# Two layers of cross-attention with routed mixture-of-experts feed-forward blocks

A Trainium2 kernel in Tile, and a series of changes to it. Each change is traced through the code, then its result is given.

The kernel runs two layers over four batches of 512 tokens; in layer 0, Python generators (`front`, `attend`, `perceive`, `choose`, `remember`) are advanced in rounds by `together`, which fixes the order in which their instructions are written. There the tensor engine does transposes and matmuls into three PSUM pools (`psT` with two slots, `pm` and `po` with three each), and the scalar and vector engines evacuate the results, which GpSimd helps to combine. `Dispatch` ranks tokens per expert and sends their rows to DRAM, and the expert tiles are then loaded, run through the feed-forward weights and gathered back. Dependencies, semaphores and slot reuse are generated from tile accesses, tiles of one tag take their slots in the order of their first writes, and `tc.manual_schedule` fixes the order of four engines over the opening of layer 0.

## The inputs

The reference program's inputs, by name, type and shape:

~~~text
x: float32 [4, 512, 256]
ctx_1024: float32 [4, 512, 256]
L0_xattn_W_diff: float32 [256, 256]
L0_xattn_b_diff: float32 [256]
L0_xattn_ln_g: float32 [256]
L0_xattn_ln_b: float32 [256]
L0_xattn_W1: float32 [1024, 256]
L0_xattn_b1: float32 [1024]
L0_xattn_W2: float32 [256, 1024]
L0_xattn_b2: float32 [256]
L0_ffn_W_in: float32 [256, 256]
L0_ffn_b_in: float32 [256]
L0_ffn_W_gate: float32 [256, 8]
L0_ffn_b_gate: float32 [8]
L0_ffn_W1: float32 [8, 256, 1024]
L0_ffn_b1: float32 [8, 1024]
L0_ffn_W2: float32 [8, 1024, 256]
L0_ffn_b2: float32 [8, 256]
L0_ffn_W_out: float32 [256, 256]
L0_ffn_b_out: float32 [256]
L1_xattn_Wq: float32 [256, 256]
L1_xattn_bq: float32 [256]
L1_xattn_Wk: float32 [256, 256]
L1_xattn_bk: float32 [256]
L1_xattn_Wv: float32 [256, 256]
L1_xattn_bv: float32 [256]
L1_xattn_Wo: float32 [256, 256]
L1_xattn_bo: float32 [256]
L1_ffn_w_red: float32 [256, 16]
L1_ffn_wg: float32 [8, 16]
L1_ffn_W1: float32 [8, 256, 512]
L1_ffn_b1: float32 [8, 512]
L1_ffn_W2: float32 [8, 512, 256]
L1_ffn_b2: float32 [8, 256]
~~~

## The kernel

This version passes the check below. Parts that the changes do not touch are left out, as marked.

~~~python
from contextlib import ExitStack
from itertools import chain
import numpy as np
import concourse.bacc as bacc
import concourse.bass as bass
import concourse.tile as tile
from concourse import mybir
from concourse._compat import with_exitstack
from concourse.bass import ts
from concourse.bass_utils import run_bass_kernel_spmd
from concourse.masks import make_identity
F32 = mybir.dt.float32
AF = mybir.ActivationFunctionType
ALU = mybir.AluOpType
AX = mybir.AxisListType
I32 = mybir.dt.int32
B, S, D = 4, 512, 256
P = 128
NT = S // P
NC = D // P
HD = 1024
NE = 8
H1 = 512
HEADS, DH = 16, 16
NG = 4
RED = 16
LN_EPS = 1e-5
P_EPS = 1e-8
N = B * S
CAP = N
ROW = D + 1
TT = 256
TILES0 = (2 * N + NE * (TT - 1)) // TT
TILES1 = (N + NE * (TT - 1)) // TT
NOWHERE = 1 << 20
@with_exitstack
def xattn_ffn_kernel(ctx: ExitStack, tc: tile.TileContext, a: dict, out: bass.AP):
    nc = tc.nc
    const = ctx.enter_context(tc.tile_pool(name="const", bufs=1))
    wpool = ctx.enter_context(tc.tile_pool(name="weights", bufs=2))
    small = ctx.enter_context(tc.tile_pool(name="small", bufs=3))
    xtp = ctx.enter_context(tc.tile_pool(name="xnT", bufs=2))
    psT = ctx.enter_context(tc.tile_pool(name="psT", bufs=2, space=bass.MemoryType.PSUM))
    fp0 = ctx.enter_context(tc.tile_pool(name="f0", bufs=1))
    layer0 = ExitStack()
    cpool = layer0.enter_context(tc.tile_pool(name="context", bufs=1))
    xs, cs = [], []
    def load_batch(b):
        xb = const.tile([P, NT, D], F32, tag=f"x{b}", name=f"x{b}")
        cb = cpool.tile([P, NT, D + 2], F32, tag=f"c{b}", name=f"c{b}")
        nc.sync.dma_start(xb, a["x"][b].rearrange("(p t) d -> p t d", t=NT))
        nc.sync.dma_start(cb[:, :, 0:D], a["ctx_1024"][b].rearrange("(p t) d -> p t d", t=NT))
        nc.gpsimd.memset(cb[:, :, D : D + 2], 1.0)
        xs.append(xb)
        cs.append(cb)
    load_batch(0)
    ident = const.tile([P, P], F32, tag="ident", name="ident")
    make_identity(nc, ident)
    halved = const.tile([P, NT], F32, tag="halved", name="halved")
    nc.gpsimd.memset(halved, -0.5)
    def rows(name, n=D):
        w = const.tile([P, NC, n], F32, tag=name, name=name)
        nc.sync.dma_start(w, a[name].rearrange("(c p) n -> p c n", p=P))
        return w
    def columns(name):
        w = const.tile(list(a[name].shape), F32, tag=name, name=name)
        nc.sync.dma_start(w, a[name])
        return w
    def spread_row(name, n=D):
        w = const.tile([P, n], F32, tag=name, name=name)
        nc.sync.dma_start(w, a[name].partition_broadcast(P))
        return w
    def packed(name):
        padded = wpool.tile([P, NC, HEADS, 32], F32, tag="w2", name=f"{name}_in")
        w = const.tile([P, NC, HEADS, DH], F32, tag=name, name=name)
        nc.sync.dma_start(padded, a[name].rearrange("(c p) (h r) -> p c h r", p=P, r=32))
        def pack():
            for c in range(NC):
                nc.gpsimd.tensor_copy(w[:, c, :, :], padded[:, c, :, 1 : 1 + DH])
        return w.rearrange("p c h d -> p c (h d)"), pack
    def packed_column(name):
        w = const.tile([P, NC], F32, tag=name, name=name)
        for hd in range(HEADS):
            c, r = divmod(hd * DH, P)
            g, j = divmod(hd, 4)
            nc.sync.dma_start(w[r : r + DH, c : c + 1], a[name][32 * j + 1 : 32 * j + 1 + DH, g : g + 1])
        return w
    def load_w1(ap, n):
        w = wpool.tile([P, NC, n], F32, tag="w1", name="w1")
        nc.sync.dma_start(w, ap.rearrange("(c p) n -> p c n", p=P))
        return w
    def load_w2(ap, n):
        w = wpool.tile([P, n // P, D], F32, tag="w2", name="w2")
        nc.sync.dma_start(w, ap.rearrange("(k p) n -> p k n", p=P))
        return w
# ... lines 96 to 104 left out
    w_in = const.tile([P, NC, D + NE], F32, tag="w_in", name="w_in")
# ... lines 106 to 110 left out
    def load_later():
        w_out, b_out = rows("L0_ffn_W_out"), spread_row("L0_ffn_b_out")
        (wq, pack), bo = packed("Wq_pad"), spread_row("L1_xattn_bo")
        pack()
        bq = packed_column("bq_pad")
        wo = const.tile([P, NC, D], F32, tag="wo", name="wo")
        for hd in range(HEADS):
            c, r = divmod(hd * DH, P)
            nc.sync.dma_start(wo[r : r + DH, c, :], a["Wo_pad"][32 * hd + 1 : 32 * hd + 1 + DH, :])
        w_red, wg = rows("L1_ffn_w_red", RED), columns("L1_ffn_wg")
        return w_out, b_out, wq, bo, bq, wo, w_red, wg
    before = const.tile([P, P], F32, tag="before", name="before")
    ones = const.tile([P, P], F32, tag="ones", name="ones")
    region = const.tile([P, NT, NE], F32, tag="region", name="region")
    full = const.tile([P, NE, CAP // TT], F32, tag="full", name="full")
    number = const.tile([P, TILES0, NE], F32, tag="number", name="number")
    falling = const.tile([P, NT, NE], F32, tag="falling", name="falling")
    nowhere = const.tile([P, ROW], F32, tag="nowhere", name="nowhere")
    def constants():
        nc.gpsimd.memset(nowhere[:, 0:D], 0.0)
        nc.gpsimd.iota(
            nowhere[:, D:ROW].bitcast(I32), pattern=[[0, 1]], base=NOWHERE, channel_multiplier=0
        )
        nc.gpsimd.memset(before, 1.0)
        nc.gpsimd.affine_select(
            before, before, pattern=[[1, P]], compare_op=ALU.is_gt, fill=0.0, base=0, channel_multiplier=-1
        )
        nc.gpsimd.memset(ones, 1.0)
        for e in range(NE):
            nc.gpsimd.memset(falling[:, :, e : e + 1], float(NE - e))
            nc.gpsimd.memset(region[:, :, e : e + 1], float(e * CAP))
        for j in range(CAP // TT):
            nc.gpsimd.memset(full[:, :, j : j + 1], float(j * TT))
        for i in range(TILES0):
            nc.gpsimd.memset(number[:, i, :], float(i))
    sent = [tc.dram_tile([(NE + 1) * CAP, ROW], F32, name=f"sent{layer}") for layer in range(2)]
    came = [tc.dram_tile([picks * N, D], F32, name=f"came{layer}") for layer, picks in enumerate((2, 1))]
    PIECES = 16
    def clear(layer):
        n = (NE + 1) * CAP // PIECES
        for i in range(PIECES):
            piece = nc.sync.dma_start(
                sent[layer][i * n : (i + 1) * n, :].rearrange("(p r) w -> p r w", p=P),
                nowhere.unsqueeze(1).to_broadcast([P, n // P, ROW]),
            )
            tc.keep_in_program_order(piece)
            yield
    keys = [tc.dram_tile([D, S], F32, name=f"keys{b}") for b in range(B)]
    values = [tc.dram_tile([P, NT * D], F32, name=f"values{b}") for b in range(B)]
    def pad(n):
        for _ in range(n):
            yield
    def over(v, n):
        return v.unsqueeze(2).to_broadcast([P, v.shape[1], n])
    def per_token(v, n=NT):
        return v.unsqueeze(1).to_broadcast([P, n, v.shape[1]])
    def normalize(dst, src, engine=None):
        n = src.shape[1]
        stats = small.tile([P, n, nc.vector.BN_STATS_DIM], F32, tag="stats", name="stats")
        mv = small.tile([P, n, nc.vector.BN_AGGR_DIM], F32, tag="mv", name="mv")
        var = small.tile([P, n], F32, tag="var", name="var")
        rstd = small.tile([P, n], F32, tag="rstd", name="rstd")
        for t in range(n):
            nc.vector.bn_stats(stats[:, t, :], src[:, t, 0:D])
            nc.vector.bn_aggr(mv[:, t, :], stats[:, t, :])
        nc.vector.tensor_scalar(var, mv[:, :, 1], LN_EPS, None, ALU.add)
        nc.gpsimd.tensor_tensor(rstd, var, halved[:, 0:n], ALU.pow)
        for t in range(n):
            (engine or nc.vector).tensor_scalar(
                dst[:, t, 0:D], src[:, t, 0:D], mv[:, t, 0:1], rstd[:, t : t + 1], ALU.subtract, ALU.mult
            )
    def transposed(dst, src, finish=None):
        for c in range(NC):
            ps = psT.tile([P, S], F32, tag="psT", name="psTr")
            for t in range(NT):
                nc.tensor.transpose(ps[:, ts(t, P)], src[:, t, ts(c, P)], ident)
            if finish is not None:
                finish(dst[:, c, :], ps, c)
            elif c % 2:
                nc.scalar.copy(dst[:, c, :], ps)
            else:
                nc.vector.tensor_copy(dst[:, c, :], ps)
    def first_max(lg, ones, k):
        n = lg.shape[1]
        m = small.tile([P, n], F32, tag=f"fm_m{k}", name=f"fm_m{k}")
        key = small.tile([P, n, NE], F32, tag=f"fm_k{k}", name=f"fm_k{k}")
        top = small.tile([P, n], F32, tag=f"fm_t{k}", name=f"fm_t{k}")
        nc.vector.tensor_reduce(m, lg, AX.X, ALU.max)
        nc.vector.tensor_tensor(key, lg, over(m, NE), ALU.is_equal)
        nc.vector.tensor_tensor(key, key, falling[:, 0:n, :], ALU.mult)
        nc.vector.tensor_reduce(top, key, AX.X, ALU.max)
        nc.vector.tensor_tensor(ones[:, :, k, :], key, over(top, NE), ALU.is_equal)
        return m
    class Dispatch:
        def __init__(self, layer, pool):
            self.layer, self.pool, self.group = layer, pool, f"send{layer}"
            self.seen = pool.tile([P, NT + 1, NE], F32, tag="seen0", name="seen0")
            nc.vector.memset(self.seen[:, 0, :], 0.0)
        def rows_of(self, b, picks, pool):
            self.rows = []
            for k in range(picks):
                r = pool.tile([P, NT, ROW], F32, tag=f"rows{k}", name=f"rows{k}", bufs=1)
                nc.gpsimd.iota(
                    r[:, :, D:ROW].bitcast(I32), pattern=[[1, NT], [0, 1]], base=k * N + b * S, channel_multiplier=NT
                )
                self.rows.append(r)
            return self.rows
        def send(self, b, tts, chosen, psum, tag):
# ... lines 219 to 222 left out
            if picks == 2:
                both = small.tile([P, n, NE], F32, tag="both", name="both")
# ... lines 225 to 227 left out
            rank = psum.tile([P, n, NE], F32, tag=tag, name="rank")
            nc.tensor.matmul(rank, before, both, start=True, stop=False)
            nc.tensor.matmul(rank, ones, seen[:, these, :], start=False, stop=True)
            place = small.tile([P, n, NE], F32, tag="place", name="place")
            mine = small.tile([P, n, picks, NE], F32, tag="mine", name="mine")
            at = small.tile([P, n, picks], F32, tag="at", name="at")
            slot = pool.tile([P, n, picks], I32, tag="slot", name="slot", bufs=2)
# ... lines 235 to 250 left out
            if tts[-1] == NT - 1:
                nxt = pool.tile([P, NT + 1, NE], F32, tag=f"seen{(b + 1) % 2}", name=f"seen{b + 1}")
                nc.vector.tensor_copy(nxt[:, 0, :], seen[:, NT, :])
                self.seen = nxt
        def plan(self, psum, tag):
            pool = self.pool
            pn = psum.tile([P, NE], F32, tag=tag, name="pn")
            nc.tensor.matmul(pn, ones, self.seen[:, 0, :], start=True, stop=True)
            n = small.tile([P, NE], F32, tag="n", name="n")
            nc.vector.tensor_copy(n, pn)
            more = small.tile([P, NE, CAP // TT], F32, tag="more", name="more")
            nc.vector.tensor_tensor(more, over(n, CAP // TT), full, ALU.is_gt)
            count = small.tile([P, NE], F32, tag="count", name="count")
            nc.vector.tensor_reduce(count, more, AX.X, ALU.add)
            end = small.tile([P, NE], F32, tag="end", name="end")
            nc.vector.tensor_tensor_scan(end, ones[:, 0:NE], count, 0.0, ALU.mult, ALU.add)
            past = small.tile([P, TILES0, NE], F32, tag="past", name="past")
            e = small.tile([P, TILES0], F32, tag="e_of", name="e_of")
            first = small.tile([P, TILES0], F32, tag="first", name="first")
# ... lines 270 to 280 left out
            total = pool.tile([P, 1], I32, tag="total_i", name="total_i")
            nc.vector.tensor_copy(total, end[:, NE - 1 : NE])
            self.total = nc.values_load(total[0:1, 0:1], min_val=0, max_val=TILES0)
            self.row = pool.tile([P, TILES0], I32, tag="row_i", name="row_i")
            self.expert = pool.tile([P, TILES0], I32, tag="expert_i", name="expert_i")
            nc.vector.tensor_copy(self.row, first)
            nc.vector.tensor_copy(self.expert, e)
        def tiles(self, n_tiles, usual, n, w1_all, w2_all, b1_all, b2_all, func, tp, midp, pm_pool, po_pool, also):
            def load(i):
                e = nc.sync.value_load(self.expert[0:1, i : i + 1], min_val=0, max_val=NE - 1)
                row = nc.sync.value_load(self.row[0:1, i : i + 1], min_val=0, max_val=NE * CAP)
                rows = tp.tile([P, TT // P, ROW], F32, tag="rows", name="rows")
                nc.sync.dma_start(rows, sent[self.layer][bass.ds(row, TT), :].rearrange("(s p) w -> p s w", p=P))
                w1 = load_w1(w1_all[bass.ds(e, 1)].rearrange("o d n -> (o d) n"), n)
                w2 = load_w2(w2_all[bass.ds(e, 1)].rearrange("o k d -> (o k) d"), n)
                b1 = tp.tile([P, n // P], F32, tag="b1", name="b1")
                nc.sync.dma_start(b1, b1_all[:, bass.ds(e * (n // P), n // P)])
                b2 = tp.tile([P, D], F32, tag="b2", name="b2")
                nc.sync.dma_start(b2, b2_all[bass.ds(e, 1), :].to_broadcast([P, D]))
                return rows, w1, w2, b1, b2
            def turn(rows):
                ps = psT.tile([P, NC, TT // P, P], F32, tag="psT", name="psIn")
                for u in range(TT // P):
                    for c in range(NC):
                        nc.tensor.transpose(ps[:, c, u, :], rows[:, u, ts(c, P)], ident)
                inT = tp.tile([P, NC, TT], F32, tag="inT", name="inT")
                nc.vector.tensor_copy(inT, ps.rearrange("p c u n -> p c (u n)"))
                return inT
            def give(rows, w2, b2, mid):
                y = tp.tile([P, TT // P, D], F32, tag="y", name="y")
                def take(u, po):
                    nc.vector.tensor_tensor(y[:, u, :], po, b2, ALU.add)
                    i = nc.gpsimd.indirect_dma_start(
# ... lines 314 to 323 left out
            def run(first, last):
                rows, w1, w2, b1, b2 = load(first)
                inT = turn(rows)
                for i in range(first, last):
                    mid = hidden(w1, n, inT, b1, func, midp, pm_pool)
                    now = rows, w2, b2, mid
                    if i + 1 < last:
                        rows, w1, w2, b1, b2 = load(i + 1)
                        inT = turn(rows)
                    give(*now)
                    next(also, None)
# ... lines 335 to 337 left out
    def hidden(w1, n, inT, bias, func, midp, psum):
        m = inT.shape[2]
        mid = midp.tile([P, n // P, m], F32, tag="mid", name="mid")
        for k in range(n // P):
            pm = psum.tile([P, m], F32, tag="pm", name="pm")
            for c in range(NC):
                nc.tensor.matmul(pm, w1[:, c, ts(k, P)], inT[:, c, :], start=c == 0, stop=c == NC - 1)
            if func == AF.Relu and k % 2:
                nc.vector.tensor_scalar(mid[:, k, :], pm, bias[:, k : k + 1], 0.0, ALU.add, ALU.max)
            else:
                nc.scalar.activation(mid[:, k, :], pm, func, bias=bias[:, k : k + 1])
        return mid
    def project(mid, w2, psum, use):
        n = mid.shape[1]
        for t in range(mid.shape[2] // P):
            po = psum.tile([P, D], F32, tag="po", name="po")
            for k in range(n):
                nc.tensor.matmul(po, mid[:, k, ts(t, P)], w2[:, k, :], start=k == 0, stop=k == n - 1)
            use(t, po)
    def probabilities(p, log, src):
        s = small.tile([P, NT], F32, tag="pr_s", name="pr_s")
        r = small.tile([P, NT], F32, tag="pr_r", name="pr_r")
        nc.scalar.activation(p, src, AF.Tanh)
        yield
        nc.vector.tensor_scalar(p, p, 0.499, 0.5, ALU.mult, ALU.add)
        nc.vector.tensor_reduce(s, p, AX.X, ALU.add)
        nc.vector.tensor_scalar(s, s, P_EPS, None, ALU.add)
        nc.vector.reciprocal(r, s)
        for t in range(NT):
            nc.vector.tensor_scalar(p[:, t, :], p[:, t, :], r[:, t : t + 1], P_EPS, ALU.mult, ALU.max)
        yield
        nc.scalar.activation(log, p, AF.Ln)
        yield
    def negated(dst, ps, c):
        if c % 2:
            nc.scalar.mul(dst, ps, -1.0)
        else:
            nc.vector.tensor_scalar(dst, ps, -1.0, None, ALU.mult)
    def affine(dst, ps, c):
        nc.vector.tensor_scalar(dst, ps, ln_g_col[:, c : c + 1], ln_b_col[:, c : c + 1], ALU.mult, ALU.add)
    with tc.tile_pool(name="l0a", bufs=2) as lp, tc.tile_pool(name="l0tmp", bufs=2) as tp, tc.tile_pool(
        name="l0mid", bufs=1
    ) as midp, tc.tile_pool(
        name="l0p_m", bufs=3, space=bass.MemoryType.PSUM
    ) as pm_pool, tc.tile_pool(name="l0p_o", bufs=3, space=bass.MemoryType.PSUM) as po_pool:
        qs, ps_, logs, fs = {}, {}, {}, {}
        def front(b):
            xb, cb = xs[b], cs[b]
            q = qs[b] = lp.tile([P, NT, D], F32, tag="q", name=f"q{b}")
            qp = ps_[b] = tp.tile([P, NT, D], F32, tag="qp", name="qp")
            ql = logs[b] = tp.tile([P, NT, D], F32, tag="ql", name="ql")
            kp = tp.tile([P, NT, D], F32, tag="kp", name="kp", bufs=1)
            kl = tp.tile([P, NT, D], F32, tag="kl", name="kl", bufs=1)
            normalize(q, xb)
            yield
            of_q, of_k = probabilities(qp, ql, q), probabilities(kp, kl, cb[:, :, 0:D])
            for of in of_k, of_q, of_k, of_q, of_k, of_q:
                next(of)
                yield
            nc.vector.tensor_tensor(qp, qp, kp, ALU.subtract)
            nc.gpsimd.tensor_tensor(q, q, per_token(b_diff), ALU.add)
            yield
            nc.vector.tensor_tensor(ql, ql, kl, ALU.subtract)
            yield
        def attend(b):
            cb, q = cs[b], qs[b]
            dT = xtp.tile([P, NC, S], F32, tag="xnT", name="dT")
            lT = lp.tile([P, NC, S], F32, tag="lT", name="lT")
            transposed(dT, ps_[b])
            yield
            transposed(lT, logs[b])
            yield
            es = lp.tile([P, NT, S], F32, tag="es", name="es", bufs=1)
            for m in range(NT):
                pm = pm_pool.tile([P, S], F32, tag="pm", name="pm_sid")
                for c in range(NC):
                    nc.tensor.matmul(pm, lT[:, c, ts(m, P)], dT[:, c, :], start=c == 0, stop=c == NC - 1)
                nc.scalar.activation(es[:, m, :], pm, AF.Exp, scale=-1.0 / D**0.5)
                yield
            neg = tp.tile([P, NT, D], F32, tag="neg", name="neg", bufs=1)
            for t in range(NT):
                pf = po_pool.tile([P, D + 2], F32, tag="po", name="pf")
                for m in range(NT):
                    nc.tensor.matmul(pf, es[:, m, ts(t, P)], cb[:, m, :], start=m == 0, stop=m == NT - 1)
                rs = small.tile([P, 1], F32, tag="rs", name="rs")
                nc.vector.reciprocal(rs, pf[:, D : D + 1])
                nc.vector.scalar_tensor_tensor(
                    neg[:, t, :], pf[:, 0:D], rs, cb[:, t, 0:D], ALU.mult, ALU.subtract
                )
                yield
            diffT = lp.tile([P, NC, S], F32, tag="lT", name="diffT")
            transposed(diffT, neg, negated)
            yield
            f = fs[b] = lp.tile([P, NT, D], F32, tag="f", name="f")
            for t in range(NT):
                pd = po_pool.tile([P, D], F32, tag="po", name="pd")
                for c in range(NC):
                    nc.tensor.matmul(pd, diffT[:, c, ts(t, P)], wdT[:, c, :], start=c == 0, stop=c == NC - 1)
                nc.vector.tensor_tensor(f[:, t, :], pd, q[:, t, :], ALU.add)
                yield
        def perceive(b):
            xb, f = xs[b], fs[b]
            h = tp.tile([P, NT, D], F32, tag="h", name="h", bufs=1)
            normalize(h, f)
            nc.gpsimd.tensor_tensor(f, f, per_token(b2_mlp), ALU.add)
            nc.gpsimd.tensor_tensor(xb, xb, per_token(ln_b), ALU.add)
            yield
            hT = xtp.tile([P, NC, S], F32, tag="xnT", name="hT")
            transposed(hT, h, affine)
            yield
            mid = midp.tile([P, HD // P, S], F32, tag="mid", name="mid")
            for k in range(HD // P):
                pm = pm_pool.tile([P, S], F32, tag="pm", name="pm")
                for c in range(NC):
                    nc.tensor.matmul(pm, w1_mlp[:, c, ts(k, P)], hT[:, c, :], start=c == 0, stop=c == NC - 1)
                nc.scalar.activation(mid[:, k, :], pm, AF.Gelu, bias=b1_mlp[:, k : k + 1])
                yield
            for t in range(NT):
                po = po_pool.tile([P, D], F32, tag="po", name="po")
                for k in range(HD // P):
                    nc.tensor.matmul(
                        po, mid[:, k, ts(t, P)], w2_mlp[:, k, :], start=k == 0, stop=k == HD // P - 1
                    )
                    if k % 4 == 3:
                        yield
                nc.vector.tensor_tensor(f[:, t, :], po, f[:, t, :], ALU.add)
                if t % 2:
                    fo, xo = f[:, t - 1 : t + 1, :], xb[:, t - 1 : t + 1, :]
                    normalize(fo, fo)
                    nc.vector.tensor_tensor(fo, fo, per_token(ln_g, 2), ALU.mult)
                    nc.vector.tensor_tensor(xo, xo, fo, ALU.add)
                    made.add((b, t // 2))
        def gate_weights():
            ps = psT.tile([P, NC, D], F32, tag="psT", name="psW")
            for m in range(NC):
                for c in range(NC):
                    nc.tensor.transpose(ps[:, m, ts(c, P)], w_in[:, c, ts(m, P)], ident)
            turned = xtp.tile([P, NC, D], F32, tag="xnT", name="turned")
            nc.scalar.copy(turned, ps)
            b_all = xtp.tile([P, NC, P], F32, tag="xnT", name="b_all")
            nc.vector.tensor_copy(b_all, b_in.unsqueeze(2).to_broadcast([P, NC, P]))
            yield
            pg = psT.tile([P, NC, NE], F32, tag="psT", name="pw")
            for c in range(NC):
                for m in range(NC):
                    nc.tensor.matmul(
                        pg[:, c, :], turned[:, m, ts(c, P)], w_gate[:, m, :], start=m == 0, stop=m == NC - 1
                    )
            nc.vector.tensor_copy(w_in[:, :, D : D + NE], pg)
            pb = psT.tile([P, D + NE], F32, tag="psT", name="pb")
            for c in range(NC):
                nc.tensor.matmul(pb[:, ts(c, P)], b_all[:, c, :], ident, start=True, stop=True)
            for c in range(NC):
                nc.tensor.matmul(pb[:, D : D + NE], b_all[:, c, :], w_gate[:, c, :], start=c == 0, stop=c == NC - 1)
            nc.vector.tensor_copy(b_row, pb)
            nc.vector.tensor_tensor(b_row[:, D : D + NE], b_row[:, D : D + NE], b_gate, ALU.add)
            yield
        def select_weights():
            sq = small.tile([NE, RED], F32, tag="wg_sq", name="wg_sq")
            nrm = small.tile([NE, 1], F32, tag="wg_n", name="wg_n")
            nc.vector.tensor_tensor(sq, wg, wg, ALU.mult)
            nc.vector.tensor_reduce(nrm, sq, AX.X, ALU.add)
            nc.vector.tensor_scalar(nrm, nrm, 1e-8, None, ALU.max)
            nc.gpsimd.tensor_tensor(nrm, nrm, halved[0:NE, 0:1], ALU.pow)
            nc.vector.tensor_scalar(sq, wg, nrm, None, ALU.mult)
            yield
            pw = psT.tile([P, S], F32, tag="psT", name="pw")
            nc.tensor.transpose(pw[0:RED, D : D + NE], sq, ident[0:NE, 0:NE])
            for c in range(NC):
                nc.tensor.transpose(pw[0:RED, ts(c, P)], w_red[:, c, :], ident)
            turned = xtp.tile([P, NC, S], F32, tag="xnT", name="turned")
            nc.vector.tensor_copy(turned[0:RED, 0, 0 : D + NE], pw[0:RED, 0 : D + NE])
            yield
            pg = psT.tile([P, NC, NE], F32, tag="psT", name="pw")
            for c in range(NC):
                nc.tensor.matmul(
                    pg[:, c, :], turned[0:RED, 0, ts(c, P)], turned[0:RED, 0, D : D + NE], start=True, stop=True
                )
            nc.vector.tensor_copy(w_sel, pg)
            yield
        def choose(b, half):
            while (b, half) not in made:
                yield
            xb, two = xs[b], range(2 * half, 2 * half + 2)
            these = slice(2 * half, 2 * half + 2)
            if half == 0:
                send.rows_of(b, 2, tp)
            to = list(send.rows)
            xn = tp.tile([P, 2, D], F32, tag="xn", name="xn", bufs=1)
            normalize(xn, xb[:, these, :])
            yield
            ps = psT.tile([P, NC, 2, P], F32, tag="psT", name="psGate")
            for c in range(NC):
                for u in range(2):
                    nc.tensor.transpose(ps[:, c, u, :], xn[:, u, ts(c, P)], ident)
            xnT = tp.tile([P, NC, 2 * P], F32, tag="gT", name="gT", bufs=1)
            nc.scalar.copy(xnT, ps.rearrange("p c u n -> p c (u n)"))
            yield
            lg = small.tile([P, 2, NE], F32, tag="lg", name="lg")
            pts = []
            for u, t in enumerate(two):
                pt = po_pool.tile([P, D + NE], F32, tag="po", name="pt")
                for c in range(NC):
                    nc.tensor.matmul(pt, xnT[:, c, ts(u, P)], w_in[:, c, :], start=c == 0, stop=c == NC - 1)
                nc.vector.tensor_tensor(lg[:, u, :], pt[:, D : D + NE], b_row[:, D : D + NE], ALU.add)
                nc.vector.tensor_tensor(to[0][:, t, 0:D], pt[:, 0:D], b_row[:, 0:D], ALU.add)
            nc.scalar.copy(to[1][:, these, 0:D], to[0][:, these, 0:D])
            yield
            chosen = small.tile([P, 2, 2, NE], F32, tag="chosen", name="chosen")
            m1 = first_max(lg, chosen, 0)
            rest = small.tile([P, 2, NE], F32, tag="rest", name="rest")
            nc.vector.scalar_tensor_tensor(rest, chosen[:, :, 0, :], -1e30, lg, ALU.mult, ALU.add)
            m2 = first_max(rest, chosen, 1)
            yield
            send.send(b, two, chosen, po_pool, "po")
            nc.gpsimd.tensor_tensor(xb[:, these, :], xb[:, these, :], per_token(b_out, 2), ALU.add)
            yield
            if half == 0:
                shares.append(fp0.tile([P, 2, NT], F32, tag=f"share{b}", name=f"share{b}"))
            share = shares[b][:, :, these]
            nc.vector.tensor_tensor(share[:, 1, :], m2, m1, ALU.subtract)
            nc.scalar.activation(share[:, 1, :], share[:, 1, :], AF.Exp)
            nc.vector.tensor_scalar(share[:, 0, :], share[:, 1, :], 1.0, None, ALU.add)
            nc.vector.reciprocal(share[:, 0, :], share[:, 0, :])
            nc.vector.tensor_tensor(share[:, 1, :], share[:, 1, :], share[:, 0, :], ALU.mult)
            yield
        def remember(b):
            cb = cs[b]
            kc = wpool.tile([P, 2, NC, S], F32, tag="w1", name="kc")
            vc = wpool.tile([P, NT, D], F32, tag="w2", name="vc")
            cT, kc = kc[:, 0, :, :], kc[:, 1, :, :]
            for c in range(NC):
                ps = pm_pool.tile([P, S], F32, tag="pm", name="psTr1")
                for t in range(NT):
                    nc.tensor.transpose(ps[:, ts(t, P)], cb[:, t, ts(c, P)], ident)
                nc.scalar.copy(cT[:, c, :], ps)
                yield
            for m in range(NC):
                ps = pm_pool.tile([P, S], F32, tag="pm", name="pk")
                for c in range(NC):
                    nc.tensor.matmul(ps, wk[:, c, ts(m, P)], cT[:, c, :], start=c == 0, stop=c == NC - 1)
                nc.scalar.activation(kc[:, m, :], ps, AF.Identity, bias=bk[:, m : m + 1])
                yield
            nc.sync.dma_start(keys[b].rearrange("(m p) s -> p m s", p=P), kc)
            for t in range(0, NT, 2):
                pv = po_pool.tile([P, 2, D], F32, tag="po", name="pv")
                for u in range(2):
                    for c in range(NC):
                        nc.tensor.matmul(
                            pv[:, u, :], cT[:, c, ts(t + u, P)], wv[:, c, :], start=c == 0, stop=c == NC - 1
                        )
                    yield
                nc.vector.tensor_tensor(
                    vc[:, t : t + 2, :], pv, bv.unsqueeze(1).to_broadcast([P, 2, D]), ALU.add
                )
                yield
            nc.sync.dma_start(values[b], vc.rearrange("p t d -> p (t d)"))
        def part(steps, n):
            for _ in range(n):
                if next(steps, "end") == "end":
                    return
                yield
        def together(*steps):
            while steps:
                steps = [x for x in steps if next(x, "end") != "end"]
        made, shares = set(), []
        send = Dispatch(0, fp0)
        w_sel = fp0.tile([P, NC, NE], F32, tag="w_sel", name="w_sel")
        b_row = fp0.tile([P, D + NE], F32, tag="b_row", name="b_row")
        clear0 = clear(0)
        fronts, attends, mlps, memory = ([g(b) for b in range(B)] for g in (front, attend, perceive, remember))
        gates = [chain(choose(b, 0), choose(b, 1)) for b in range(B)]
        SCORES, HIDDEN = 2 + NT, 1 + HD // P
        engines = {getattr(mybir.EngineType, e) for e in ("PE", "DVE", "Activation", "Pool")}
        with tc.manual_schedule(engines=engines):
            front0, memory0 = fronts[0], memory[0]
            together(part(front0, 2))
            together(part(memory0, 2))
            pack_wk()
            together(part(front0, 2))
            together(part(memory0, 1))
            together(part(front0, 2))
            together(part(memory0, 1))
            together(front0)
            together(memory0)
            together(part(memory[1], 2))
            together(part(attends[0], 2))
            together(part(attends[0], NT), fronts[1], memory[1])
        constants()
        together(attends[0])
        next(mlps[0])
        w_out, b_out, wq, bo, bq, wo, w_red, wg = load_later()
        together(part(attends[1], SCORES), gate_weights(), part(clear0, 4))
        together(select_weights())
        for b in range(B):
            near = lambda steps, n=1: steps[b + n : b + n + 1]
            together(
                part(mlps[b], HIDDEN), *near(attends), *near(fronts, 2),
                *(part(g, 6) for g in near(gates, -1)), part(clear0, 6),
            )
            for g in near(mlps):
                next(g)
            together(
                mlps[b], *(part(g, SCORES) for g in near(attends, 2)), *near(gates, -1), part(clear0, 6),
                *(memory[2:3] if b == 2 else ()), *((gates[3], chain(pad(8), memory[3])) if b == 3 else ()),
            )
    layer0.close()
    heads = ctx.enter_context(tc.tile_pool(name="heads", bufs=1))
    kTs, vas, qTs = [], [], []
    def places(pool):
        i = len(kTs)
        kT = pool.tile([P, NG, S], F32, tag=f"kT{i}", name=f"kT{i}")
        qT = pool.tile([P, NG, S], F32, tag=f"qT{i}", name=f"qT{i}")
        va = pool.tile([P, NT, HEADS, 32], F32, tag=f"va{i}", name=f"va{i}")
        kTs.append(kT)
        qTs.append(qT)
        vas.append(va)
        for w in (kT, qT, va):
            tc.keep_in_program_order(nc.gpsimd.memset(w, 0.0))
            yield
        tc.keep_in_program_order(nc.gpsimd.memset(va[:, :, :, 0:1], 1.0))
        for r in range(4):
            tc.keep_in_program_order(nc.gpsimd.memset(kT[32 * r : 32 * r + 1, :, :], 1.0))
            yield
    def fetch(b):
# ... lines 663 to 670 left out
        vc = heads.tile([P, NT, HEADS, DH], F32, tag="vc", name="vc1")
# ... lines 672 to 676 left out
    with tc.tile_pool(name="f0tmp", bufs=2) as tp, tc.tile_pool(
        name="f0mid", bufs=2
    ) as midp, tc.tile_pool(
        name="f0p_m", bufs=3, space=bass.MemoryType.PSUM
    ) as pm_pool, tc.tile_pool(name="f0p_o", bufs=3, space=bass.MemoryType.PSUM) as po_pool:
# ... lines 682 to 688 left out
        for b in range(B):
            y1 = tp.tile([P, NT, D], F32, tag="xn", name="y1")
            y2 = tp.tile([P, NT, D], F32, tag="tT", name="y2")
# ... lines 692 to 698 left out
            aT = xtp.tile([P, NC, S], F32, tag="xnT", name="aT")
            transposed(aT, y1)
            def add_x(t, po, xb=xs[b]):
                nc.vector.tensor_tensor(xb[:, t, :], po, xb[:, t, :], ALU.add)
            project(aT, w_out, po_pool, add_x)
    after = ExitStack()
    fp = after.enter_context(tc.tile_pool(name="f1", bufs=1))
    shares1 = []
    with tc.tile_pool(name="l1a", bufs=2) as lp, tc.tile_pool(name="l1s", bufs=1) as sp, tc.tile_pool(
        name="l1p_s", bufs=6, space=bass.MemoryType.PSUM
    ) as ps_pool:
        AHEAD = 2
# ... lines 711 to 714 left out
        def flipped(dst, src, name):
            for c in range(NC):
                ps = psT.tile([P, S], F32, tag="psT", name=name)
                for t in range(NT):
                    nc.tensor.transpose(ps[:, ts(t, P)], src[:, t, ts(c, P)], ident)
                nc.scalar.copy(dst[:, c, :], ps)
                yield
        def prepare(b):
            xb = xs[b]
            xn = sp.tile([P, NT, D], F32, tag="xn", name="xn1")
            xnT = xtp.tile([P, NC, S], F32, tag="xnT", name="xnT1")
            qc = qcs[b] = sp.tile([P, NC, S], F32, tag="qc", name="qc")
# ... lines 727 to 730 left out
            for m in range(NC):
                ps = psT.tile([P, S], F32, tag="psT", name="pq")
# ... lines 733 to 749 left out
        def scores(kind, i, t, head):
            b, g = divmod(i, NG)
            r = slice(32 * head, 32 * head + 32)
            sc = ps_pool.tile([P, S], F32, tag="sc", name="scT" if kind else "sc")
            of, by = (kTs, qTs) if kind else (qTs, kTs)
            return sc, (of[b % 2][r, g, ts(t, P)], by[b % 2][r, g, :])
        def quartet(i, n):
# ... lines 757 to 767 left out
            for kind, head, sc, _ in made:
                if kind:
                    ex = exs[t, head] = lp.tile([P, S], F32, tag="ex", name="ex", bufs=10)
# ... lines 771 to 774 left out
        def put_greatest(i):
            b, g = divmod(i, NG)
            pt = psT.tile([P, S], F32, tag="psT", name="pt")
            for t in range(NT):
                nc.tensor.transpose(pt[:, ts(t, P)], nms[i % 2][:, t, :, :].rearrange("p j r -> p (j r)"), ident)
            nc.vector.tensor_tensor(qTs[b % 2][:, g, :], pt, qTs[b % 2][:, g, :], ALU.add)
        def weigh(i, t, av):
            b, g = divmod(i, NG)
            for head in range(4):
                nc.tensor.matmul(
                    av[32 * head : 32 * head + 32, :],
                    vas[b % 2][:, t, 4 * g + head, :],
                    exs.pop((t, head)),
                    start=t == 0,
                    stop=t == NT - 1,
                )
        def divide(i, avs):
            b, g = divmod(i, NG)
            if g == 0:
                ctxs[b] = lp.tile([P, NT, HEADS, DH], F32, tag="ctx", name="ctx")
            ps = psT.tile([P, NT, 4, 32], F32, tag="psT", name="psCtx")
            for t in range(NT):
                nc.tensor.transpose(ps[:, t, :, :].rearrange("p j r -> p (j r)"), avs[:, ts(t, P)], ident)
            rs = small.tile([P, NT, 4], F32, tag="rs1", name="rs1")
# ... lines 799 to 805 left out
        def finish(b):
            xb = xs[b]
            cxT = xtp.tile([P, NC, S], F32, tag="xnT", name="cxT")
            yield from flipped(cxT, ctxs[b].rearrange("p t h d -> p t (h d)"), "psTr2")
            for t in range(0, NT, 2):
                po = psT.tile([P, 2, D], F32, tag="psT", name="po1")
                for u in range(2):
                    for c in range(NC):
                        nc.tensor.matmul(
                            po[:, u, :], cxT[:, c, ts(t + u, P)], wo[:, c, :], start=c == 0, stop=c == NC - 1
                        )
                nc.vector.tensor_tensor(xb[:, t : t + 2, :], po, xb[:, t : t + 2, :], ALU.add)
                yield
        def choose(b):
            (to,) = send.rows_of(b, 1, fp)
            xnT = xtp.tile([P, NC, S], F32, tag="xnT", name="xnT2")
            normalize(to, xs[b], nc.gpsimd if b < B - 1 else nc.vector)
            yield from pad(2)
            yield from flipped(xnT, to, "psTr3")
            pg = psT.tile([P, NT, NE], F32, tag="psT", name="pg1")
            for t in range(NT):
                for c in range(NC):
                    nc.tensor.matmul(
                        pg[:, t, :], xnT[:, c, ts(t, P)], w_sel[:, c, :], start=c == 0, stop=c == NC - 1
                    )
            lg = small.tile([P, NT, NE], F32, tag="lg", name="lg1")
            nc.vector.tensor_copy(lg, pg)
            chosen = small.tile([P, NT, 1, NE], F32, tag="chosen", name="chosen1")
            m1 = first_max(lg, chosen, 0)
            yield from pad(2)
            send.send(b, range(NT), chosen, psT, "psT")
            score = fp.tile([P, NT], F32, tag=f"score{b}", name=f"score{b}")
            z = small.tile([P, NT, NE], F32, tag="z", name="z")
            nc.vector.tensor_tensor(z, lg, over(m1, NE), ALU.subtract)
            nc.scalar.activation(z, z, AF.Exp)
            nc.vector.tensor_reduce(score, z, AX.X, ALU.add)
            nc.vector.reciprocal(score, score)
            shares1.append(score)
            yield
        nms = []
        for i in range(2):
            nms.append(sp.tile([P, NT, 4, 32], F32, tag=f"nm{i}", name="nm"))
# ... lines 848 to 850 left out
        def step():
            while side and next(side[0], "end") == "end":
                side.pop(0)
        with tc.manual_schedule(engines={mybir.EngineType.PE}):
# ... lines 855 to 860 left out
            for i in range(-AHEAD, groups + 1):
                if (i + AHEAD) % NG == 0 and (i + AHEAD) // NG + 1 < B:
                    side.append(prepare((i + AHEAD) // NG + 1))
                for n in range(2 * NT):
# ... lines 865 to 867 left out
                    if n == 0 and i > 0:
                        weigh(i - 1, NT - 1, av)
                        avs = lp.tile([P, S], F32, tag="avs", name="avs")
                        nc.scalar.copy(avs, av)
                    elif n % 2 == 0 and n and 0 <= i < groups:
                        if t == 0:
                            av = psT.tile([P, S], F32, tag="psT", name="av")
# ... lines 875 to 889 left out
    with tc.tile_pool(name="f1tmp", bufs=2) as tp, tc.tile_pool(
        name="f1mid", bufs=2
    ) as midp, tc.tile_pool(
        name="f1p_m", bufs=3, space=bass.MemoryType.PSUM
    ) as pm_pool, tc.tile_pool(name="f1p_o", bufs=3, space=bass.MemoryType.PSUM) as po_pool:
# ... lines 895 to 900 left out
        for b in range(B):
            y1 = tp.tile([P, NT, D], F32, tag="y1", name="y1")
# ... lines 903 to 909 left out
_AS_THEY_ARE = [
# ... lines 911 to 916 left out
def _columns(v):
    return v.reshape(-1, P).T
def _head_columns(w, first=0.0):
    padded = np.zeros((w.shape[0], HEADS, 32), np.float32)
    padded[:, :, 0] = first
    padded[:, :, 1 : 1 + DH] = w.reshape(-1, HEADS, DH)
    return padded.reshape(w.shape[0], HEADS * 32)
def kernel(**inputs):
# ... lines 925 to 942 left out
    for name, v in laid.items():
        v = np.ascontiguousarray(v)
        arrays[f"in_{name}"] = v
        aps[name] = nc.dram_tensor(f"in_{name}", v.shape, mybir.dt.from_np(v.dtype), kind="ExternalInput").ap()
    out = nc.dram_tensor("out_x", (B, S, D), F32, kind="ExternalOutput").ap()
# ... lines 948 to 952 left out
~~~

## The check

Each version is built for the chip and then run in the instruction-level simulator with its race detector on. The run must end, and the outputs must be finite and agree with the reference within bounds. A version can fail by a data race (a PSUM bank conflict among them), a semaphore race, a deadlock, NaN or inf, wrong values, a read of memory that it has not written, or a refusal by the build. The simulator fills memory that was never written with NaN and refuses most reads of bytes that still belong to an earlier tile. Tile gives a tile its slot at its first write; tiles of one tag take their slots in the order in which the code first writes them, while other ready work may be reordered; a deadlock over slots is found when the kernel is built.

## Change 1, to the kernel above

This one passes the check and is taken as given; a later change starts from it.

~~~diff
--- before.py
+++ after.py
@@ -71,7 +71,7 @@
         nc.sync.dma_start(w, a[name].partition_broadcast(P))
         return w
     def packed(name):
-        padded = wpool.tile([P, NC, HEADS, 32], F32, tag="w2", name=f"{name}_in")
+        padded = wpool.tile([P, NC, HEADS, 32], F32, tag="w1", name=f"{name}_in")
         w = const.tile([P, NC, HEADS, DH], F32, tag=name, name=name)
         nc.sync.dma_start(padded, a[name].rearrange("(c p) (h r) -> p c h r", p=P, r=32))
         def pack():
@@ -391,8 +391,8 @@
             normalize(q, xb)
             yield
             of_q, of_k = probabilities(qp, ql, q), probabilities(kp, kl, cb[:, :, 0:D])
-            for of in of_k, of_q, of_k, of_q, of_k, of_q:
-                next(of)
+            for _ in of_k:
+                next(of_q)
                 yield
             nc.vector.tensor_tensor(qp, qp, kp, ALU.subtract)
             nc.gpsimd.tensor_tensor(q, q, per_token(b_diff), ALU.add)
@@ -608,23 +608,12 @@
         fronts, attends, mlps, memory = ([g(b) for b in range(B)] for g in (front, attend, perceive, remember))
         gates = [chain(choose(b, 0), choose(b, 1)) for b in range(B)]
         SCORES, HIDDEN = 2 + NT, 1 + HD // P
-        engines = {getattr(mybir.EngineType, e) for e in ("PE", "DVE", "Activation", "Pool")}
-        with tc.manual_schedule(engines=engines):
-            front0, memory0 = fronts[0], memory[0]
-            together(part(front0, 2))
-            together(part(memory0, 2))
-            pack_wk()
-            together(part(front0, 2))
-            together(part(memory0, 1))
-            together(part(front0, 2))
-            together(part(memory0, 1))
-            together(front0)
-            together(memory0)
-            together(part(memory[1], 2))
-            together(part(attends[0], 2))
-            together(part(attends[0], NT), fronts[1], memory[1])
+        next(fronts[0])
+        pack_wk()
+        together(fronts[0], part(memory[0], 2))
         constants()
-        together(attends[0])
+        together(part(attends[0], SCORES), memory[0], fronts[1])
+        together(attends[0], memory[1])
         next(mlps[0])
         w_out, b_out, wq, bo, bq, wo, w_red, wg = load_later()
         together(part(attends[1], SCORES), gate_weights(), part(clear0, 4))
~~~

## Change 2, on top of change 1

This one passes the check and is taken as given; some later changes start from it.

~~~diff
--- before.py
+++ after.py
@@ -600,7 +600,7 @@
         def together(*steps):
             while steps:
                 steps = [x for x in steps if next(x, "end") != "end"]
-        made, shares = set(), []
+        made, xns, shares = set(), {}, []
         send = Dispatch(0, fp0)
         w_sel = fp0.tile([P, NC, NE], F32, tag="w_sel", name="w_sel")
         b_row = fp0.tile([P, D + NE], F32, tag="b_row", name="b_row")
~~~

## Change 3, to the kernel above

~~~diff
--- before.py
+++ after.py
@@ -573,14 +573,14 @@
                 nc.scalar.copy(cT[:, c, :], ps)
                 yield
             for m in range(NC):
-                ps = pm_pool.tile([P, S], F32, tag="pm", name="pk")
+                ps = psT.tile([P, S], F32, tag="psT", name="pk")
                 for c in range(NC):
                     nc.tensor.matmul(ps, wk[:, c, ts(m, P)], cT[:, c, :], start=c == 0, stop=c == NC - 1)
                 nc.scalar.activation(kc[:, m, :], ps, AF.Identity, bias=bk[:, m : m + 1])
                 yield
             nc.sync.dma_start(keys[b].rearrange("(m p) s -> p m s", p=P), kc)
             for t in range(0, NT, 2):
-                pv = po_pool.tile([P, 2, D], F32, tag="po", name="pv")
+                pv = psT.tile([P, 2, D], F32, tag="psT", name="pv")
                 for u in range(2):
                     for c in range(NC):
                         nc.tensor.matmul(
~~~

The change moves the `pk` and `pv` tiles of `remember` from the `pm` and `po` PSUM pools to the two-slot `psT` pool. Two things are to be checked: whether `pv`, held across a yield, can always be finished and released when other generators ask for `psT` slots, and whether the program order fixed by `tc.manual_schedule` agrees with the `psT` slot order.

`pv` is written in one step, completed in the next and added into `vc` in the third. Rest of `memory0` runs alone. `memory[1]` shares its group with the score steps of `attends[0]`, which use `pm`, and `fronts[1]`, which uses no PSUM. At `b == 2` the only other `psT` tile is the `psGate` of `gates[1]` in round 2, while `pv` begins in round 5. At `b == 3`, `pad(8)` delays `pv` to round 13, and the last `psGate` is written in round 12. No other `psT` tile is first written during a `pv`'s life, and one slot would be left for it.

Inside `tc.manual_schedule` the `psT` sequence is two `pk` and two `pv` of batch 0, four `psTr` of `attends[0]`, then two `pk` and two `pv` of batch 1. The activation, addition or copy that empties each tile is written before the next tile's first write. Program order on the engines therefore frees every slot before it is needed. Both new tiles are 2 KiB per partition, one bank each.

Verdict: it passes the check.

Result: the version passed the check.

## Change 4, on top of change 2

~~~diff
--- before.py
+++ after.py
@@ -592,44 +592,26 @@
                 )
                 yield
             nc.sync.dma_start(values[b], vc.rearrange("p t d -> p (t d)"))
-        def part(steps, n):
-            for _ in range(n):
-                if next(steps, "end") == "end":
-                    return
-                yield
         def together(*steps):
+            steps = [x for x in steps if x is not None]
             while steps:
                 steps = [x for x in steps if next(x, "end") != "end"]
         made, xns, shares = set(), {}, []
         send = Dispatch(0, fp0)
         w_sel = fp0.tile([P, NC, NE], F32, tag="w_sel", name="w_sel")
         b_row = fp0.tile([P, D + NE], F32, tag="b_row", name="b_row")
+        both = lambda b: chain(choose(b, 0), choose(b, 1))
         clear0 = clear(0)
-        fronts, attends, mlps, memory = ([g(b) for b in range(B)] for g in (front, attend, perceive, remember))
-        gates = [chain(choose(b, 0), choose(b, 1)) for b in range(B)]
-        SCORES, HIDDEN = 2 + NT, 1 + HD // P
-        next(fronts[0])
-        pack_wk()
-        together(fronts[0], part(memory[0], 2))
-        constants()
-        together(part(attends[0], SCORES), memory[0], fronts[1])
-        together(attends[0], memory[1])
-        next(mlps[0])
+        together(front(0))
+        together(remember(0))
+        together(attend(0), remember(1), front(1))
         w_out, b_out, wq, bo, bq, wo, w_red, wg = load_later()
-        together(part(attends[1], SCORES), gate_weights(), part(clear0, 4))
+        together(gate_weights())
         together(select_weights())
-        for b in range(B):
-            near = lambda steps, n=1: steps[b + n : b + n + 1]
-            together(
-                part(mlps[b], HIDDEN), *near(attends), *near(fronts, 2),
-                *(part(g, 6) for g in near(gates, -1)), part(clear0, 6),
-            )
-            for g in near(mlps):
-                next(g)
-            together(
-                mlps[b], *(part(g, SCORES) for g in near(attends, 2)), *near(gates, -1), part(clear0, 6),
-                *(memory[2:3] if b == 2 else ()), *((gates[3], chain(pad(8), memory[3])) if b == 3 else ()),
-            )
+        together(perceive(0), attend(1), front(2), clear0)
+        together(perceive(1), both(0), attend(2), front(3))
+        together(perceive(2), both(1), attend(3))
+        together(perceive(3), both(2), remember(2), both(3), remember(3))
     layer0.close()
     heads = ctx.enter_context(tc.tile_pool(name="heads", bufs=1))
     kTs, vas, qTs = [], [], []
~~~

The change replaces the staged driver of layer 0, with its `part` slices, by fewer `together` groups over freshly made generators. Two things are to be checked: whether `wk` and the tiles filled by `constants()` are written before `remember`, `clear` and `Dispatch` read them, and whether `both(2)` and `both(3)`, run in one group, use `send.rows` and `send.seen` in batch order.

The diff deletes `pack_wk()` and `constants()` and adds neither call. `wk` loses its packing copies, and `nowhere`, `before`, `ones` and `falling` lose their fills, so the code reads tiles that it never writes. The build comes first and must finish before any run.

`both(2)` has twelve yields and ends in round 13. `perceive(3)` adds `(3, 0)` to `made` in round 15. `send.rows` and `send.seen` are used in batch order.

The last group also runs `remember(2)` beside `remember(3)`. The two `w1` slots are held by `w1_mlp` and batch 2's `kc`, so batch 3's `kc` waits at `nc.scalar.copy(cT[:, c, :], ps)`. Its first `pk`, written in round 3, reads that `cT`. In tag `pm`, round 4 places hidden tile `k` = 1 and batch 2's second `pk` behind it. Without hidden tiles 1 to 7, `perceive(3)` never finishes with `w1_mlp`. Without its second `pk`, `remember(2)` never stores its keys and frees `kc`. Both holders wait for the waiter: a deadlock.

Verdict: it deadlocks.

Result: the version deadlocked.

~~~text
DeadlockException: Deadlock detected!
Tile rows0_2103 (needed by I-2104, InstIota from kernel.py::213) is waiting for a slot of tag 'rows0' (without tag= or offset=, a tile's tag is its name) of pool 'l0tmp' (bufs=1); all of that tag's slots are held by rows0_1771.
Tile rows1_2105 (needed by I-2106, InstIota from kernel.py::213) is waiting for a slot of tag 'rows1' (without tag= or offset=, a tile's tag is its name) of pool 'l0tmp' (bufs=1); all of that tag's slots are held by rows1_1773.
Tile kc_1796 (needed by I-1803, InstTensorCopy from kernel.py::573) is waiting for a slot of tag 'w1' of pool 'weights' (bufs=2); all of that tag's slots are held by kc_1788, w1_125.
If the tiles on a line above must be live at the same time, raise bufs= for their tag or give some of them another tag.
  line 919, in kernel: with tile.TileContext(nc) as tc:
~~~

## Change 5, on top of change 2

~~~diff
--- before.py
+++ after.py
@@ -164,18 +164,18 @@
         return v.unsqueeze(2).to_broadcast([P, v.shape[1], n])
     def per_token(v, n=NT):
         return v.unsqueeze(1).to_broadcast([P, n, v.shape[1]])
-    def normalize(dst, src, engine=None):
-        n = src.shape[1]
-        stats = small.tile([P, n, nc.vector.BN_STATS_DIM], F32, tag="stats", name="stats")
-        mv = small.tile([P, n, nc.vector.BN_AGGR_DIM], F32, tag="mv", name="mv")
-        var = small.tile([P, n], F32, tag="var", name="var")
-        rstd = small.tile([P, n], F32, tag="rstd", name="rstd")
-        for t in range(n):
+    def normalize(dst, src, engine=None, tts=range(NT)):
+        stats = small.tile([P, NT, nc.vector.BN_STATS_DIM], F32, tag="stats", name="stats")
+        mv = small.tile([P, NT, nc.vector.BN_AGGR_DIM], F32, tag="mv", name="mv")
+        var = small.tile([P, NT], F32, tag="var", name="var")
+        rstd = small.tile([P, NT], F32, tag="rstd", name="rstd")
+        these = slice(tts[0], tts[-1] + 1)
+        for t in tts:
             nc.vector.bn_stats(stats[:, t, :], src[:, t, 0:D])
             nc.vector.bn_aggr(mv[:, t, :], stats[:, t, :])
-        nc.vector.tensor_scalar(var, mv[:, :, 1], LN_EPS, None, ALU.add)
-        nc.gpsimd.tensor_tensor(rstd, var, halved[:, 0:n], ALU.pow)
-        for t in range(n):
+        nc.vector.tensor_scalar(var[:, these], mv[:, these, 1], LN_EPS, None, ALU.add)
+        nc.gpsimd.tensor_tensor(rstd[:, these], var[:, these], halved[:, these], ALU.pow)
+        for t in tts:
             (engine or nc.vector).tensor_scalar(
                 dst[:, t, 0:D], src[:, t, 0:D], mv[:, t, 0:1], rstd[:, t : t + 1], ALU.subtract, ALU.mult
             )
@@ -462,8 +462,9 @@
                         yield
                 nc.vector.tensor_tensor(f[:, t, :], po, f[:, t, :], ALU.add)
                 if t % 2:
+                    two = range(t - 1, t + 1)
                     fo, xo = f[:, t - 1 : t + 1, :], xb[:, t - 1 : t + 1, :]
-                    normalize(fo, fo)
+                    normalize(f, f, tts=two)
                     nc.vector.tensor_tensor(fo, fo, per_token(ln_g, 2), ALU.mult)
                     nc.vector.tensor_tensor(xo, xo, fo, ALU.add)
                     made.add((b, t // 2))
@@ -521,10 +522,10 @@
             xb, two = xs[b], range(2 * half, 2 * half + 2)
             these = slice(2 * half, 2 * half + 2)
             if half == 0:
+                xns[b] = tp.tile([P, NT, D], F32, tag="neg", name="xn", bufs=1)
                 send.rows_of(b, 2, tp)
-            to = list(send.rows)
-            xn = tp.tile([P, 2, D], F32, tag="xn", name="xn", bufs=1)
-            normalize(xn, xb[:, these, :])
+            xn, to = xns[b], list(send.rows)
+            normalize(xn, xb, tts=two)
             yield
             ps = psT.tile([P, NC, 2, P], F32, tag="psT", name="psGate")
             for c in range(NC):
~~~

The change gives `normalize` a `tts` range over full-size tiles and makes `xn` in `choose` one four-row tile per batch under tag `neg`. Two things are to be checked: whether the one `neg` slot passes between `attend` and `choose` without a circular wait, and whether the `psGate` transposes read, in each half, the rows of `xn` that `normalize` wrote for that half.

Tag `neg` has one slot. In the first group at `b` = 1, `attends[2]` precedes `part(gates[0], 6)` in each round. Round 1 writes row 0 of batch 2's `neg`, which takes the slot, and then `normalize(xn, xb, tts=two)` asks for it for batch 0's `xn`. `neg` is last read by `transposed(diffT, neg, negated)`, issued in round 5. The `psGate` transposes, which read `xn`, are issued in round 2.

Both need tag `psT`, whose tiles are first written in code order, so the `psTr` tiles of `diffT` stand behind `psGate`. `psGate` waits for `xn`, `xn` for the `neg` slot, that slot for the `diffT` transposes, and these for `psGate`'s first write. The second `psT` slot cannot help, because the order is fixed. The circle is closed.

The second place is a fault too: for `half` = 1 `normalize` fills rows 2 and 3, while the transposes still read `xn[:, u, ts(c, P)]`, rows 0 and 1. That would give wrong values in a run, but the deadlock already stops the build.

Verdict: it deadlocks.

Result: the version deadlocked.

~~~text
DeadlockException: Deadlock detected!
Tile rows0_1474 (needed by I-1475, InstIota from kernel.py::213) is waiting for a slot of tag 'rows0' (without tag= or offset=, a tile's tag is its name) of pool 'l0tmp' (bufs=1); all of that tag's slots are held by rows0_1032.
Tile rows1_1476 (needed by I-1477, InstIota from kernel.py::213) is waiting for a slot of tag 'rows1' (without tag= or offset=, a tile's tag is its name) of pool 'l0tmp' (bufs=1); all of that tag's slots are held by rows1_1034.
Tile xn_1031 (needed by I-1046, InstTensorScalarPtr from kernel.py::179) is waiting for a slot of tag 'neg' of pool 'l0tmp' (bufs=1); all of that tag's slots are held by neg_999.
If the tiles on a line above must be live at the same time, raise bufs= for their tag or give some of them another tag.
  line 938, in kernel: with tile.TileContext(nc) as tc:
~~~
